# A change to a kernel

A Trainium2 kernel in Tile for eight cores. Each change is traced through the code before it is run; then its result is given, and at the end why.

## The inputs

From the reference program:

~~~python
kernel_name = 'mk_adj_resnorm_d2_adj_r2_b83687'
~~~

The reference program's inputs, by name, type and shape, before any split over the cores:

~~~text
x: bfloat16 [16, 512, 128]
adj: bfloat16 [16, 512, 512]
L0_gnn_w_se: bfloat16 [3, 128]
L0_gnn_b_se: bfloat16 [3]
L0_gnn_conv1_w: bfloat16 [128, 128, 1]
L0_gnn_bn1_g: bfloat16 [128]
L0_gnn_bn1_b: bfloat16 [128]
L0_gnn_bn1_m: bfloat16 [128]
L0_gnn_bn1_v: bfloat16 [128]
L0_gnn_conv2_w: bfloat16 [128, 128, 17]
L0_gnn_bn2_g: bfloat16 [128]
L0_gnn_bn2_b: bfloat16 [128]
L0_gnn_bn2_m: bfloat16 [128]
L0_gnn_bn2_v: bfloat16 [128]
L0_gnn_w_msg: bfloat16 [128, 128]
L0_gnn_b_msg: bfloat16 [128]
L0_gnn_w_ih: bfloat16 [384, 256]
L0_gnn_b_ih: bfloat16 [384]
L0_gnn_w_hh: bfloat16 [384, 128]
L0_gnn_b_hh: bfloat16 [384]
L1_gnn_W: bfloat16 [128, 128]
L1_gnn_bW: bfloat16 [128]
L1_gnn_wai: bfloat16 [1, 128]
L1_gnn_bai: bfloat16 [1]
L1_gnn_waj: bfloat16 [1, 128]
L1_gnn_baj: bfloat16 [1]
~~~

## The kernel

This version passes the check below. Parts that the changes do not touch are left out, as marked.

~~~python
import concourse.tile as tile
from concourse import bass, mybir
from concourse.libnrt import ArmIdentity, fabric_of
AF = mybir.ActivationFunctionType
OP = mybir.AluOpType
ET = mybir.EngineType
BF = mybir.dt.bfloat16
I16 = mybir.dt.int16
F32 = mybir.dt.float32
F32R = mybir.dt.float32r
ALL = ("core_a", "core_b", "hbm")
NB, N, D, TAPS, PAD = 2, 512, 128, 17, 8
MASK_NEG, SINK_NEG = -9000000000000000.0, -1000000000.0
def input_shard_spec():
    return {"x": (ALL, None, None), "adj": (ALL, None, None)}
class Bank:
    def __init__(self, shape, dt, name):
        self.shape, self.dt, self.name = shape, dt, name
        self.users, self.ap, self.spare = 0, None, 0
class Step:
    def __init__(self, ways, reads, writes, bias, lag):
        self.tilt, self.hold, self.pick = 0, 0, -1
        self.ways, self.reads, self.writes, self.bias, self.lag = ways, reads, writes, bias, lag
        self.eng, self.cost, self.fn = ways[0]
        self.deps, self.succ = {}, []
        self.banks = [k for k in reads if isinstance(k, Bank)]
class Plan:
    LAT = {("PE", "PE"): 0, ("V", "V"): 127, ("A", "A"): 142, ("G", "G"): 98, ("G", "V"): 80, ("V", "G"): 190, ("V", "A"): 128,
           ("A", "V"): 152, ("A", "G"): 70, ("V", "PE"): 150, ("A", "PE"): 155}
    def __init__(self):
        self.steps, self.seen_w, self.seen_r, self.bias = [], {}, {}, 0
    def add(self, ways, reads=(), writes=(), lag=0):
        s = Step(ways, list(reads), list(writes), self.bias, lag)
        for k in s.reads:
            for w in self.seen_w.get(k, ()):
                s.deps[w] = True
        for k in s.writes:
            for r in self.seen_r.get(k, ()):
                s.deps[r] = True
            if isinstance(k, Bank):
                for w in self.seen_w.get(k, ()):
                    s.deps[w] = True
        for k in s.reads:
            self.seen_r.setdefault(k, []).append(s)
        for k in s.writes:
            if isinstance(k, Bank):
                self.seen_w[k] = [s]
                self.seen_r[k] = []
            else:
                self.seen_w.setdefault(k, []).append(s)
        for k in set(s.reads + s.writes):
            if isinstance(k, Bank):
                k.users += 1
        s.deps.pop(s, None)
        self.steps.append(s)
        return s
    def lat(self, a, b):
        return a.lag + self.LAT.get((a, b), 200 if a == "PE" else 170 if b == "PE" else 140)
    def order(self, arrivals, engine_free):
        steps = self.steps
        for s in steps:
            s.succ = []
        for s in steps:
            for d in s.deps:
                d.succ.append(s)
        for s in reversed(steps):
            s.rank = s.cost + max([s.lag + self.LAT.get((s.eng, t.eng), 150) + t.rank for t in s.succ], default=0)
        for s in steps:
            s.prio = s.rank + s.bias + s.tilt
            s.at = {}
            s.base = max([arrivals[k] for k in s.reads if k in arrivals], default=0)
            s.left = len(s.deps)
        left = {}
        for s in steps:
            for k in set(s.reads + s.writes):
                if isinstance(k, Bank):
                    left[k] = left.get(k, 0) + 1
        free_at, banks, where, ticks, reader = dict(engine_free), [0] * 8, {}, {}, {}
        todo = [s for s in steps if not s.left]
        out, end_all = [], 0
        while todo:
            best = None
            for s in todo:
                need = [k for k in s.writes if isinstance(k, Bank) and k not in where]
                t0 = 0
                if need:
                    ok = [b for b in banks if b is not None]
                    if len(ok) <= max(k.spare for k in need):
                        continue
                    t0 = min(ok)
                way = None
                for w in s.ways if s.pick < 0 else s.ways[s.pick:s.pick + 1]:
                    t = max(t0, s.base, s.at.get(w[0], 0), free_at[w[0]])
                    for k in s.banks:
                        if k in reader and reader[k][0] != w[0]:
                            t = max(t, reader[k][1] + 140)
                    if way is None or t + w[1] < way[0] + way[1][1]:
                        way = (t, w)
                key = (way[0] + s.hold, -s.prio)
                if best is None or key < best[0]:
                    best = (key, s, need, way)
            assert best, "no bank can be freed"
            _, s, need, (t, w) = best
            got = []
            for k in need:
                i = min((b, i) for i, b in enumerate(banks) if b is not None)[1]
                banks[i] = None
                where[k] = i
                got.append((k, i))
            cost = w[1]
            if w[0] == "PE":
                tick = int((t + 1906) // 3413)
                cost *= 1.0 if ticks.get(tick - 1, 0) > 1570 else 1.62
                ticks[tick] = ticks.get(tick, 0) + w[1]
            end = t + cost
            free_at[w[0]] = end
            for k in s.banks:
                if k not in reader or reader[k][1] < end:
                    reader[k] = (w[0], end)
            end_all = max(end_all, end)
            out.append((s, w, t, got))
            todo.remove(s)
            for u in s.succ:
                for x in u.ways:
                    u.at[x[0]] = max(u.at.get(x[0], 0), end + s.lag + self.LAT.get((w[0], x[0]), 200 if w[0] == "PE" else 170 if x[0] == "PE" else 140))
                u.left -= 1
                if not u.left:
                    todo.append(u)
            for k in set(s.reads + s.writes):
                if isinstance(k, Bank):
                    left[k] -= 1
                    if not left[k]:
                        banks[where[k]] = end + 190
        assert len(out) == len(steps), "unplaced steps"
        return end_all, out
    def emit(self, order, alloc):
        for s, w, t, got in order:
            for k, i in got:
                k.ap = alloc(k, i)
            w[2]()
GH = "nmpT{}"
YH = "n{}"
GATE = (0, 0)
ONE_S = (1, 1)
ADD_M = (1, 1)
HALF = (1, 1)
ON_PE = (0, 1)
BIAS_Z = (0, 1)
SPLIT_Y = (0, 0)
TILT = []
HOLD = []
PICK = []
GATHERS = [[(0, 4)], [(0, 2), (2, 4)]]
def kernel(tc, ins, outs):
    nc = tc.nc
    V, S, T, G = nc.vector, nc.scalar, nc.tensor, nc.gpsimd
    out = outs[0]
    PIECES = 3
    with tc.sbuf_pool(name="const", bufs=1) as cp, tc.psum_pool(name="banks", bufs=1) as pp:
        def const(shape, dt, name):
            return cp.tile(shape, dt, name=name)
        land = const([128, 8, NB, 512], BF, "land")
        with tc.collective(replica_groups=[list(range(8))], shared_outs=[land[:]], sems=PIECES) as cc, \
                tc.manual_schedule():
            body(tc, nc, V, S, T, G, ins, out, const, pp, land, cc)
def body(tc, nc, V, S, T, G, ins, out, const, pp, land, cc):
    idle = const([128, 512], BF, "idle")
    V.memset(idle[:], 0.0)
    ident = const([128, 128], BF, "ident")
    ones = const([128, 128], BF, "ones")
    V.memset(ones[:], 1.0)
    G.affine_select(out=ident[:], in_=ones[:], compare_op=OP.is_equal, fill=0.0, base=0,
                    pattern=[[-1, 128]], channel_multiplier=1)
    xN = const([128, NB, 4, D], BF, "xN")
    wse = const([3, D], BF, "wse")
    vB = const([4, D], BF, "vB")
    vD = const([4, D], BF, "vD")
    vC = const([9, D], BF, "vC")
    c1N = const([128, D], BF, "c1N")
    c2N = const([128, D * TAPS], BF, "c2N")
    adjN = const([128, NB, 4, N], BF, "adjN")
    wihN = const([128, 3, 2 * D], BF, "wihN")
    whhN = const([128, 3, D], BF, "whhN")
    wmN = const([128, D], BF, "wmN")
    WN = const([128, D], BF, "WN")
    bmrow = const([128, D], BF, "bmrow")
    bab = const([128, 2], BF, "bab")
    V.memset(bmrow[:], 0.0)
    V.memset(bab[:], 0.0)
    ld = nc.sync.dma_start
    bnv = ["bn1_v", "bn2_v", "bn1_g", "bn2_g", "bn1_m", "bn2_m", "bn1_b", "bn2_b"]
    def tokens(src):
        return src.rearrange("(h p k) d -> p h k d", h=2, k=2)
    def tiles(dst):
        return dst.rearrange("p (h k) d -> p h k d", h=2)
    def row(q, t, i, name):
        q(out=t[i:i + 1, :], in_=ins["L0_gnn_" + name][None, :])
    ld(out=tiles(xN[:, 0]), in_=tokens(ins["x"][0]))
    ld(out=wse[:], in_=ins["L0_gnn_w_se"][:, :])
    ld(out=tiles(xN[:, 1]), in_=tokens(ins["x"][1]))
    ld(out=tiles(adjN[:, 0]), in_=tokens(ins["adj"][0]))
    for i in range(3):
        row(ld, vB, i, bnv[i])
    row(G.dma_start, vB, 3, bnv[3])
    ld(out=c1N[:], in_=ins["L0_gnn_conv1_w"].rearrange("o i k -> o (i k)"))
    ld(out=c2N[:], in_=ins["L0_gnn_conv2_w"].rearrange("o i k -> o (i k)"))
    ld(out=wmN[:], in_=ins["L0_gnn_w_msg"][:, :])
    ld(out=bmrow[0:1], in_=ins["L0_gnn_b_msg"][None, :])
    ld(out=wihN[:], in_=ins["L0_gnn_w_ih"].rearrange("(g p) i -> p g i", p=128))
    ld(out=whhN[:], in_=ins["L0_gnn_w_hh"].rearrange("(g p) i -> p g i", p=128))
    ld(out=tiles(adjN[:, 1]), in_=tokens(ins["adj"][1]))
    ld(out=WN[:], in_=ins["L1_gnn_W"][:, :])
    for i in range(4):
        row(G.dma_start, vD, i, bnv[4 + i])
    nhalf = const([128, 4], F32, "nhalf")
    V.memset(nhalf[:], -0.5)
    warm = const([128, 4], F32, "warm")
    S.activation(warm[:], nhalf[:], AF.Exp)
    share = const([128, 128], BF, "share")
    V.memset(share[:], 1.0 / 128)
    root = const([128, 2], BF, "root")
    V.memset(root[0:64], 0.07177734375 / 64)
    V.memset(root[64:128], ((4e-5 * D) ** 0.5 - 0.07177734375) / 64)
    Wrep = const([128, 96], BF, "Wrep")
    V.memset(Wrep[:], 0.0)
    hpad = const([128, NB, 2, 266], BF, "hpad")
    V.memset(hpad[:, :, :, 0:4], 0.0)
    V.memset(hpad[:, :, :, 260:], 0.0)
    zS = [const([128, 4, 129], BF, f"zS{b}") for b in range(NB)]
    wide = [const([128, 4, N + 1], F32, f"wd{b}") for b in range(NB)]
    R = [const([96, 512], F32R, f"R{b}") for b in range(NB)]
    L = [const([96, 512], F32R, f"L{b}") for b in range(NB)]
    for b in range(NB):
        V.memset(zS[b][:, :, 128:129], 1.0)
        V.memset(wide[b][:, :, 512:513], -SINK_NEG)
        if not b:
            V.memset(R[b][32:64].bitcast(F32), -1.0)
            V.memset(L[b][0:32].bitcast(F32), -1.0)
    cen = const([128, 128], BF, "cen")
    cenm = const([128, 128], BF, "cenm")
    plan = Plan()
    def dcost(n, x=1.0):
        return 65 + n / 0.96 / x
    def acost(n, aps=0, sb=0):
        return (93 if sb else 51) + 0.833 * n + 93 * aps
    def dve(n, fn, r, w, x=1.0):
        plan.add([("V", dcost(n, x), fn)], r, w)
    def act(n, fn, r, w, aps=0, sb=0):
        plan.add([("A", acost(n, aps, sb), fn)], r, w)
    def pool(cost, fn, r, w, lag=0):
        plan.add([("G", cost, fn)], r, w, lag)
    def pe(n, fn, r, w):
        plan.add([("PE", 0.514 * n, fn)], r, w)
    def evac(n, dst, src, r, w, x=1.0):
        plan.add([("V", dcost(n, x), lambda: V.tensor_copy(dst, src())), ("A", acost(n), lambda: S.copy(dst, src()))], r, w)
    def either(n, fn, r, w, x=1.0):
        plan.add([("V", dcost(n, x), lambda: fn(V)), ("G", (2.2 if x > 1 else 2.4) * n + 30, lambda: fn(G))], r, w)
    def mm(bank, sub, lhsT, rhs, start, stop, n, r):
        pe(n, lambda: T.matmul(sub(bank.ap), lhsT=lhsT, rhs=rhs, start=start, stop=stop, skip_group_check=True),
           r, [bank])
    def load_vc():
        for k, (dst, src) in enumerate(((vC[0:3, :], ins["L0_gnn_b_ih"].rearrange("(g p) -> g p", p=128)),
                                        (vC[3:6, :], ins["L0_gnn_b_hh"].rearrange("(g p) -> g p", p=128)),
                                        (vC[6:7, :], ins["L1_gnn_wai"][:, :]), (vC[7:8, :], ins["L1_gnn_waj"][:, :]),
                                        (vC[8:9, :], ins["L1_gnn_bW"][None, :]), (bab[0:1, 0:1], ins["L1_gnn_bai"][None, :]),
                                        (bab[0:1, 1:2], ins["L1_gnn_baj"][None, :]))):
            pool(500, lambda dst=dst, src=src: G.dma_start(out=dst, in_=src), [], ["vC" if k < 5 else "bab"], 2000)
    def stay_warm():
        for k in range(4):
            p = Bank([128, 512], F32, f"warm{k}")
            p.spare = 2
            mm(p, whole, idle[:, 0:128], idle[:], True, True, 512, ["warm"])
    def warm_up():
        p = Bank([128, 512], F32, "warmps")
        for k in range(4):
            mm(p, whole, idle[:, 0:128], idle[:], True, True, 512, [])
    whole = lambda ap: ap[:]
    xT = [const([128, 512], BF, f"xT{b}") for b in range(NB)]
    msg = [const([128, 4, 128], BF, f"msg{b}") for b in range(NB)]
    wmT = const([128, 128], BF, "wmT")
    def tposes(bank, srcs, r, n=128, k=128):
        def go():
            for i, s in enumerate(srcs):
                T.transpose(bank.ap[:, i] if len(srcs) > 1 else bank.ap[:], s, ident[0:k, 0:k])
        pe(n * len(srcs), go, r, [bank])
    def x_front(b):
        p = Bank([128, 4, 128], BF, f"xTp{b}")
        tposes(p, [xN[:, b, j] for j in range(4)], [f"x{b}"])
        evac(512, xT[b][:], lambda: p.ap[:].rearrange("p j q -> p (j q)"), [p], [f"xT{b}"], 2)
    def wse_prep():
        p = Bank([128, 3], BF, "wsep")
        tposes(p, [wse[:]], ["wse"], 3, 3)
        dve(9, lambda: V.tensor_copy(Wrep[:].rearrange("c (k w) -> c k w", w=32)[:, :, 0:3],
                                     p.ap[:].unsqueeze(1).broadcast_to([128, 3, 3])), [p], ["Wrep"])
    def sim(b):
        p2 = Bank([96, 512], F32, f"SS{b}")
        if ONE_S[b]:
            p = p2
        else:
            p = Bank([64, 512], F32, f"S{b}")
            mm(p, whole, Wrep[:, 0:64], xT[b][:], True, True, 512, ["Wrep", f"xT{b}"])
        mm(p2, whole, Wrep[:], xT[b][:], True, True, 512, ["Wrep", f"xT{b}"])
        h = 0.5 ** 0.5
        act(512, lambda: S.activation(R[b][0:32], p.ap[0:32], AF.Square, scale=h), [p], [f"RL{b}"])
        act(512, lambda: S.activation(L[b][32:64], p.ap[32:64], AF.Square, scale=h), [p], [f"RL{b}"])
        evac(512, R[b][64:96], lambda: p2.ap[64:96], [p2], [f"RL{b}"])
        evac(512, L[b][64:96], lambda: p2.ap[64:96], [p2], [f"RL{b}"])
    def wm_prep():
        p = Bank([128, 128], BF, "wmp")
        tposes(p, [wmN[:]], ["wm"])
        evac(128, wmT[:], lambda: p.ap[:], [p], ["wmT"], 2)
    bmb = const([128, 128], BF, "bmb")
    def bm_prep():
        p = Bank([128, 128], F32, "bmp")
        mm(p, whole, ones[:], bmrow[:], True, True, 128, ["bm"])
        evac(128, bmb[:], lambda: p.ap[:], [p], ["bmb"])
    def message(b):
        p = Bank([128, 4, 128], F32, f"msgp{b}")
        def go():
            if not ADD_M[b]:
                T.matmul(p.ap[:], lhsT=ones[:], rhs=bmrow[:].unsqueeze(1).broadcast_to([128, 4, 128]),
                         start=True, stop=False, skip_group_check=True)
            for j in range(4):
                T.matmul(p.ap[:, j], lhsT=xT[b][:, 128 * j:128 * j + 128], rhs=wmT[:], start=(ADD_M[b] and j == 0),
                         stop=(j == 3), skip_group_check=True)
# ... lines 326 to 343 left out
                def go(i=i, pa=pa, h=h):
                    for j in range(4):
                        T.transpose(pa.ap[:, i, j], adjN[:, b, j].rearrange("p (h q k) -> p h k q", h=2, k=2)[:, h, i],
                                    ident[:])
# ... lines 348 to 390 left out
            def go(p=pw, k0=k0, kn=kn):
                for k in range(kn):
                    T.matmul(p.ap[:, k], lhsT=c2v[:, k0 + k], rhs=dg2[:], start=(k == 0), stop=True,
                             skip_group_check=True)
# ... lines 395 to 400 left out
    PARTS = [[(0, 256), (256, 512)] if HALF[b] else [(0, 512)] for b in range(NB)]
    def conv(b):
# ... lines 403 to 417 left out
        ue, to = [const([128, 256], F32, f"{nm}{b}") for nm in ("ue", "to")]
# ... lines 419 to 426 left out
        either(256, lambda o: o.tensor_tensor(hp(ve[:]), xk[:, 0], hp(ue[:]), OP.add), [f"ue{b}", f"xT{b}"], [f"ve{b}"])
        every = [f"xcT{b}{t}" for t in range(len(PARTS[b]))]
        plan.add([("V", dcost(256, 4) + 63, lambda: V.tensor_scalar(ck[:, 0], hp(ve[:]), bi[:, 1:2], 0.0, OP.add, OP.max)),
                  ("A", acost(256, 1, 1), lambda: S.activation(ck[:, 0], hp(ve[:]), AF.Relu, bias=bi[:, 1:2]))],
                 [f"ve{b}", "bi"], every)
        for t, (lo, hi) in enumerate(PARTS[b]):
            conv_part(b, t, lo // 2, hi // 2, mix, t2, vo, ck)
    def conv_part(b, t, lo, hi, mix, t2, vo, ck):
        n = hi - lo
        q = Bank([128, n], F32, f"cs{b}{t}")
        for a in range(9):
            lhsT, key = (wsum[:, a], "wsum") if a < 8 else (w2T[:, 16], "w2T4")
            mm(q, whole, lhsT, mix[:, a + lo:a + hi], a == 0, a == 8, n, [key, f"mix{b}"])
        dve(n + 64, lambda: V.scalar_tensor_tensor(vo[:, lo:hi], q.ap[:], bi[:, 1:2], t2[:, lo:hi], OP.add, OP.add),
            [q, "bi", f"t2{b}"], [f"vo{b}{t}"])
        dst = ck[:, 1, lo // 128:hi // 128]
        src = vo[:, lo:hi].rearrange("d (h p) -> d h p", p=128)
        plan.add([("V", dcost(n, 4), lambda: V.tensor_scalar(dst, src, 0.0, None, OP.max)),
                  ("A", acost(n, 0, 1), lambda: S.activation(dst, src, AF.Relu))], [f"vo{b}{t}"], [f"xcT{b}{t}"])
    wihT = const([128, 2, 3, 128], BF, "wihT")
    whhT = const([128, 3, 128], BF, "whhT")
    WT = const([128, 128], BF, "WT")
# ... lines 449 to 491 left out
        def go():
            T.matmul(p3.ap[:, 0:128], lhsT=bWrep[:], rhs=cen[:], start=True, stop=True, skip_group_check=True)
            T.matmul(p3.ap[:, 128:130], lhsT=bWrep[:], rhs=cb[:, 6:8], start=False, stop=False, skip_group_check=True)
            T.matmul(p3.ap[:, 128:130], lhsT=ones[:], rhs=bab[:], start=False, stop=True, skip_group_check=True)
# ... lines 496 to 502 left out
    SQ = float(D) ** 0.5
    def gru(b):
        tiles_ = [const([128, 512], BF, f"{nm}{b}") for nm in ("tr", "tz", "q", "zm", "w", "n", "e", "wq", "x3")]
        x3 = tiles_[-1]
        plan.add([("V", dcost(512, 4), lambda: V.tensor_scalar(x3[:], xT[b][:], 3.0, None, OP.mult)),
                  ("G", 1452, lambda: G.tensor_scalar(x3[:], xT[b][:], 3.0, None, OP.mult))], [f"xT{b}"], [f"x3{b}"])
        for t, (lo, hi) in enumerate(PARTS[b]):
            gru_part(b, t, lo, hi, *tiles_)
    def gru_part(b, u, lo, hi, tr, tz, q, zm, w, n, e, w0, x3):
        c, N_, B = slice(lo, hi), hi - lo, f"{b}{u}"
        for dst, name, g in ((tr, "r", 0), (tz, "z", 1)):
            p = Bank([128, N_], F32, f"{name}{B}")
# ... lines 515 to 529 left out
            def wpool():
                G.tensor_tensor(w0[:, c], tz[:, c], xT[b][:, c], OP.mult)
                G.tensor_tensor(w[:, c], w0[:, c], x3[:, c], OP.add)
# ... lines 533 to 548 left out
        for h in range(lo // 256, hi // 256):
            K = f"{b}{h}"
            py = Bank([128, 2, 129], F32, f"y{K}")
            for k, (src, key, wt) in enumerate(terms):
                def go(src=src, wt=wt, k=k, py=py, h=h):
                    for i in range(2):
                        c0 = 256 * h + 128 * i
                        T.matmul(py.ap[:, i, 0:128], lhsT=src[:, c0:c0 + 128], rhs=wt[:], start=(i == 0 and k == 0),
                                 stop=(k == len(terms) - 1), skip_group_check=True)
                    if not k:
                        T.matmul(py.ap[:, :, 128], lhsT=ones[:], rhs=root[:], start=False, stop=True,
                                 skip_group_check=True)
                pe(256 if k else 300, go, [key, "cen", "cenm", YH.format(B)] if k < len(terms) - 1 else [key], [py])
            ss, r = [const([128, 2], F32, f"{nm}{K}") for nm in ("ss", "rb")]
            for i in range(2):
                junk = const([128, 129], BF, f"junk{K}{i}")
                act(129, lambda i=i, junk=junk, ss=ss, py=py: S.activation(junk[:], py.ap[:, i], AF.Square, scale=1 / SQ,
                                                                          accum_out=ss[:, i:i + 1]), [py], [f"ss{K}"], 1)
            pool(664, lambda r=r, ss=ss: G.tensor_tensor(r[:], ss[:], nhalf[:, 0:2], OP.pow), [f"ss{K}"], [f"rb{K}"])
            def onact(h=h, r=r, py=py):
                for i in range(2):
                    S.activation(x1[b][:, 2 * h + i], py.ap[:, i, 0:128], AF.Copy, scale=r[:, i:i + 1])
            plan.add([("V", dcost(256), lambda h=h, r=r, py=py: V.tensor_tensor(
                          x1[b][:, 2 * h:2 * h + 2], py.ap[:, :, 0:128], r[:].unsqueeze(2).broadcast_to([128, 2, 128]), OP.mult)),
                      ("A", 2 * acost(128, 1), onact)], [py, f"rb{K}"], [f"x1{K}"])
            pt = Bank([128, 2, 128], BF, f"x1Tp{K}")
            tposes(pt, [x1[b][:, 2 * h + i] for i in range(2)], [f"x1{K}"])
            evac(256, x1T[b][:, 256 * h:256 * h + 256], lambda pt=pt: pt.ap[:].rearrange("p a b -> p (a b)"), [pt],
                 [f"x1T{b}{h}"], 2)
    negm = [const([128, 4, N], BF, f"negm{b}") for b in range(NB)]
    yo = [land[:, 0, b].rearrange("p (j d) -> p j d", j=4) for b in range(NB)]
    def mask(b):
        for j in range(4):
            plan.add([("G", 1880, lambda j=j: G.tensor_scalar(negm[b][:, j], adjN[:, b, j], 0.0, MASK_NEG, OP.is_le, OP.mult)),
                      ("V", dcost(512, 4), lambda j=j: V.tensor_scalar(negm[b][:, j], adjN[:, b, j], 0.0, MASK_NEG,
                                                                       OP.is_le, OP.mult))], [f"adj{b}"], [f"ng{b}{j}"])
    def attn(b):
        vjx, vix, cx, kj, ki, kc = vj8, vi8, C8, "vj8", "vi8", "C8"
        X1T = [f"x1T{b}0", f"x1T{b}1"]
        def natural(sub, lhsT, r, start, stop):
            for h in range(2):
                mm(sub, lambda ap, h=h: ap[:, 256 * h:256 * h + 256], lhsT,
                   x1T[b][:, 256 * h:256 * h + 256].rearrange("d (k p) -> d p k", k=2), start and not h, stop, 256,
                   r + ([f"x1T{b}{h}"] if start else X1T))
        ajb = Bank([128, 512], F32, f"ajb{b}")
        natural(ajb, vjx[:], [kj], True, True)
        ajS = const([128, 512], BF, f"ajS{b}")
        evac(512, ajS[:], lambda: ajb.ap[:], [ajb], [f"ajS{b}"])
        ajL = const([128, 512], BF, f"ajL{b}")
        if not ON_PE[b]:
            plan.add([("V", dcost(512, 4), lambda: V.tensor_scalar(ajL[:], ajS[:], 0.25, None, OP.mult)),
                      ("A", acost(512, 0, 1), lambda: S.activation(ajL[:], ajS[:], AF.Copy, scale=0.25)),
                      ("G", 1452, lambda: G.tensor_scalar(ajL[:], ajS[:], 0.25, None, OP.mult))], [f"ajS{b}"], [f"ajL{b}"])
        pai = Bank([128, 4], F32, f"ai{b}")
        def go():
            for j in range(4):
                T.matmul(pai.ap[:, j:j + 1], lhsT=x1T[b][:, 128 * j:128 * j + 128], rhs=vix[:], start=(j == 0),
                         stop=(j == 3), skip_group_check=True)
        pe(200, go, [ki] + X1T, [pai])
        ai = const([128, 4], F32, f"aiS{b}")
        dve(66, lambda: V.tensor_scalar(ai[:], pai.ap[:], cx[:], None, OP.add), [pai, kc], [f"ai{b}"])
        for h in range(2):
            pz = Bank([128, 2, 128], F32, f"zz{b}{h}")
            def goz(pz=pz, h=h):
                for j in range(2):
                    c0 = 256 * h + 128 * j
                    T.matmul(pz.ap[:, j], lhsT=x1T[b][:, c0:c0 + 128], rhs=WT[:], start=(j == 0),
                             stop=(j == 1), skip_group_check=True)
                if BIAS_Z[b]:
                    T.matmul(pz.ap[:], lhsT=share[:], rhs=bWb[:].unsqueeze(1).broadcast_to([128, 2, 128]), start=False,
                             stop=True, skip_group_check=True)
            pe(512 if BIAS_Z[b] else 256, goz, ["WT", f"x1T{b}{h}"] + ["bWb"] * BIAS_Z[b], [pz])
            zd = zS[b][:, 2 * h:2 * h + 2, 0:128]
            if BIAS_Z[b]:
                evac(256, zd, lambda pz=pz: pz.ap[:], [pz], [f"zS{b}"])
            else:
                dve(256, lambda pz=pz, zd=zd: V.tensor_tensor(zd, pz.ap[:], bWb[:].unsqueeze(1).broadcast_to([128, 2, 128]), OP.add),
                    [pz, "bWb"], [f"zS{b}"])
        for h in range(2):
            K = f"{b}{h}"
            mx, den, ss, rb = [const([128, 2], F32, f"{nm}{K}") for nm in ("mx", "den", "ssb", "rrb")]
            ws, sk = wide[b][:, 2 * h:2 * h + 2], const([128, 2, 514], BF, f"pr{K}")
            for i in range(2):
                j = 2 * h + i
                rl = const([128, 512], BF, f"rl{K}{i}")
                plan.add([("V", dcost(512, 4) + 63, lambda rl=rl, j=j: V.tensor_scalar(rl[:], ajS[:], ai[:, j:j + 1], 0.0, OP.add, OP.max)),
                          ("A", acost(512, 1, 1), lambda rl=rl, j=j: S.activation(rl[:], ajS[:], AF.Relu, bias=ai[:, j:j + 1])),
                          ("G", 1961, lambda rl=rl, j=j: G.tensor_scalar(rl[:], ajS[:], ai[:, j:j + 1], 0.0, OP.add, OP.max))],
                         [f"ajS{b}", f"ai{b}"], [f"rl{K}{i}"])
                if ON_PE[b]:
                    pm = Bank([128, 512], F32, f"pm{K}{i}")
                    pm.spare = 1
                    mm(pm, whole, ident[:], negm[b][:, j], True, False, 512, [f"ng{b}{j}"] + X1T)
                    natural(pm, vj2[:], ["vj2"], False, True)
                    key, low = pm, lambda pm=pm: pm.ap[:]
                else:
                    nm = const([128, 512], BF, f"nm{K}{i}")
                    either(512, lambda o, nm=nm, j=j: o.tensor_tensor(nm[:], negm[b][:, j], ajL[:], OP.add),
                           [f"ng{b}{j}", f"ajL{b}"], [f"nm{K}{i}"], 2)
                    key, low = f"nm{K}{i}", lambda nm=nm: nm[:]
                dve(524, lambda i=i, ws=ws, mx=mx, rl=rl, low=low: V.tensor_tensor_reduce(
                    ws[:, i, 0:512], rl[:], low(), scale=-1.0, scalar=-SINK_NEG, op0=OP.add, op1=OP.min,
                    accum_out=mx[:, i:i + 1]), [f"rl{K}{i}", key], [f"mx{K}{i}", f"w{K}{i}"])
                act(512, lambda i=i, ws=ws, mx=mx, sk=sk: S.activation(sk[:, i, 0:513], ws[:, i], AF.Exp, scale=-1.0,
                                                                           bias=mx[:, i:i + 1]),
                    [f"w{K}{i}", f"mx{K}{i}"], [f"pr{K}{i}"], 1, 1)
            po = Bank([128, 2, 129], F32, f"po{K}")
            pt = Bank([128, 2, 4, 128], BF, f"pt{K}")
            y = const([128, 2, 129], F32, f"y2{K}")
            for i in range(2):
                def gop(pr=sk[:, i, 0:512], pt=pt, i=i):
                    for jm in range(4):
                        T.transpose(pt.ap[:, i, jm], pr.rearrange("p (h q k) -> p h k q", h=2, k=2)[:, jm // 2, jm % 2], ident[:])
                pe(512, gop, [f"pr{K}{i}"], [pt])
                pT = const([128, 4, 128], BF, f"pT{K}{i}")
                evac(512, pT[:], lambda pt=pt, i=i: pt.ap[:, i], [pt], [f"pT{K}{i}"], 2)
                def gov(pT=pT, po=po, i=i):
                    for jm in range(4):
                        T.matmul(po.ap[:, i], lhsT=pT[:, jm], rhs=zS[b][:, jm], start=(i == 0 and jm == 0),
                                 stop=(jm == 3), skip_group_check=True)
                pe(516, gov, [f"pT{K}{i}", f"zS{b}"], [po])
            dve(8, lambda den=den, po=po, sk=sk: V.tensor_tensor(den[:], po.ap[:, :, 128], sk[:, :, 512], OP.add),
                [po, f"pr{K}0", f"pr{K}1"], [f"den{K}"])
            dve(8, lambda den=den, y=y: V.tensor_scalar(y[:, :, 128], den[:], (1e-5 * D) ** 0.5, None, OP.mult),
                [f"den{K}"], [f"dd{K}"])
            if SPLIT_Y[b]:
                dx = const([128, 2, 128], F32, f"dx{K}")
                either(256, lambda o, dx=dx, den=den, h=h: o.tensor_tensor(
                    dx[:], x1[b][:, 2 * h:2 * h + 2], den[:].unsqueeze(2).broadcast_to([128, 2, 128]), OP.mult),
                    [f"den{K}", f"x1{K}"], [f"dx{K}"])
                dve(256, lambda y=y, dx=dx, po=po: V.tensor_tensor(y[:, :, 0:128], po.ap[:, :, 0:128], dx[:], OP.add),
                    [po, f"dx{K}"], [f"y2{K}0", f"y2{K}1"])
            for i in range(2):
                j = 2 * h + i
                if not SPLIT_Y[b]:
                    dve(190, lambda y=y, i=i, j=j, po=po, den=den: V.scalar_tensor_tensor(
                        y[:, i, 0:128], x1[b][:, j], den[:, i:i + 1], po.ap[:, i, 0:128], OP.mult, OP.add),
                        [po, f"den{K}", f"x1{K}"], [f"y2{K}{i}"])
                junk = const([128, 129], F32, f"junkb{K}{i}")
                plan.add([("A", acost(129, 1, 1), lambda y=y, i=i, ss=ss, junk=junk: S.activation(
                               junk[:], y[:, i], AF.Square, scale=1 / SQ, accum_out=ss[:, i:i + 1])),
                          ("V", dcost(137), lambda y=y, i=i, ss=ss, junk=junk: V.tensor_tensor_reduce(
                               junk[:], y[:, i], y[:, i], scale=1.0 / D, scalar=0.0, op0=OP.mult, op1=OP.add,
                               accum_out=ss[:, i:i + 1]))], [f"y2{K}{i}", f"dd{K}"], [f"ss2{K}"])
            pool(664, lambda ss=ss, rb=rb: G.tensor_tensor(rb[:], ss[:], nhalf[:, 0:2], OP.pow), [f"ss2{K}"], [f"rrb{K}"])
            def yact(y=y, rb=rb, h=h):
                for i in range(2):
                    S.activation(yo[b][:, 2 * h + i], y[:, i, 0:128], AF.Copy, scale=rb[:, i:i + 1])
            plan.add([(e, c, lambda y=y, rb=rb, h=h, o=o: o.tensor_tensor(
                yo[b][:, 2 * h:2 * h + 2], y[:, :, 0:128], rb[:].unsqueeze(2).broadcast_to([128, 2, 128]), OP.mult))
                for e, c, o in (("V", 337, V), ("G", 570, G))] + [("A", 2 * acost(128, 1, 1), yact)],
                [f"rrb{K}", f"y2{K}0", f"y2{K}1"], [f"yo{K}"])
        for n, (lo, hi) in enumerate(GATHERS[b]):
            pool(400, lambda n=n, lo=lo, hi=hi: gather(b, lo, hi, n + sum(len(g) for g in GATHERS[:b])),
                 [f"yo{b}{h}" for h in range(2) if lo <= 2 * h < hi], [f"sent{b}{n}"], 2500)
            plan.add([("Q", 728 * (hi - lo), lambda: None)], [f"sent{b}{n}"], [f"stored{b}{n}"])
    def gather(b, lo, hi, piece):
        src = yo[b][:, lo:hi].rearrange("p j d -> p (j d)")
        lnd = land[:, :, b, D * lo:D * hi]
        dst = out.rearrange("(r b) (h p k) d -> b h p r (k d)", b=NB, h=2, k=2)[b]
        fab = fabric_of("TRN2")
        everyone = [ArmIdentity(k, n=128) for k in range(128)]
        by_logical = {a.logical: a for a in everyone}
        sem = cc.sems[piece]
        for arm in tc.SwitchCoreId(engines=[ET.Pool, ET.SP], n=128):
            rank = arm.logical % 8
            base = arm.logical - rank
            r0 = by_logical[base].pa
            mask = lambda a: fab.get_dma_mask(a.pa.rid, int(a.pa.se_id), r0.rid, int(r0.se_id))
            if rank:
                cc.remote_dma(lnd[:, rank], src, remote_sem=sem, pid=r0.pnc,
                              routing_id=r0.rid, dma_engine_mask=mask(arm))
            else:
                inc = sum(bin(mask(by_logical[base + r])).count("1") for r in range(1, 8))
                cc.wait_entry_barrier(synchronizes=[])
                cc.wait_inc(sem, inc, acquire=[lnd[:, 1:]])
                for h in range(lo // 2, hi // 2):
                    nc.sync.dma_start(out=dst[h], in_=land[:, :, b, 256 * h:256 * h + 256])
    warm_up()
    plan.bias = -20000
    plan.add([("V", 541, lambda: V.memset(R[1][32:64].bitcast(F32), -1.0)),
              ("G", 600, lambda: G.memset(R[1][32:64].bitcast(F32), -1.0))], [], ["RL1"])
    plan.add([("V", 541, lambda: V.memset(L[1][0:32].bitcast(F32), -1.0)),
              ("G", 600, lambda: G.memset(L[1][0:32].bitcast(F32), -1.0))], [], ["RL1"])
    for o, src, x, op, r, w in ((cen, ident, -1.0 / 128, OP.add, [], "cen"), (cenm, cen, -1.0, OP.mult, ["cen"], "cenm")):
        plan.add([("V", 103, lambda o=o, src=src, x=x, op=op: V.tensor_scalar(o[:], src[:], x, None, op)),
                  ("G", 420, lambda o=o, src=src, x=x, op=op: G.tensor_scalar(o[:], src[:], x, None, op))], r, [w])
    plan.bias = 30000
    for b in range(NB):
        x_front(b)
    wse_prep()
    wm_prep()
    if any(ADD_M):
        bm_prep()
    conv_prep()
    load_vc()
    gate_prep()
    attn_prep()
    for b in range(NB):
        plan.bias = 30000 * (1 - b)
        sim(b)
        message(b)
        nmp(b)
        conv(b)
        gru(b)
        plan.bias = 0 * (1 - b)
        mask(b)
        attn(b)
    plan.bias = -90000
    stay_warm()
    arrivals = dict(x0=2400, wse=2400, x1=3150, adj0=4750, vB=4780, c1=4980, c2=6750, wm=6950, bm=6950, wih=7550, whh=8100, adj1=9650, W=9850, warm=2400, vD=6800, vC=9900)
    engine_free = dict(V=2050, A=1500, G=4150, PE=550, Q=0)
    for s, t, h, k in zip(plan.steps, TILT, HOLD, PICK):
        s.tilt, s.hold, s.pick = t, h, k
    plan.arrv, plan.efv = arrivals, engine_free
    best = plan.order(arrivals, engine_free)
    plan.emit(best[1], lambda k, i: pp.tile(k.shape, k.dt, name=k.name, tag=f"bank{i}"))
    return best
~~~

## The check

Each version is built for the chip and then run in the instruction-level simulator with its race detector on. The run must end, and the outputs must be finite and agree with the reference within bounds. A version can fail by a data race, a semaphore race, a deadlock, NaN or inf, wrong values, a read of memory that it has not written, or a refusal by the build. The simulator fills memory that was never written with NaN and refuses most reads of bytes that still belong to an earlier tile. Tile gives a tile its slot at its first write; tiles of one tag take their slots in the order in which the code first writes them, while other ready work may be reordered; a deadlock over slots is found when the kernel is built.

## Change 1, to the kernel above

~~~diff
--- before.py
+++ after.py
@@ -147,20 +147,20 @@
 ON_PE = (0, 1)
 BIAS_Z = (0, 1)
 SPLIT_Y = (0, 0)
-TILT = []
-HOLD = []
-PICK = []
-GATHERS = [[(0, 4)], [(0, 2), (2, 4)]]
+TILT = [238251, 238579, 767972, 661070, 694934, 553851, 612187, 608256, 193334, 557079, 190911, 224678, 88343, 557315, 703310, 217568, 693206, 635018, 846810, 575004, 556629, 634520, 680816, 580270, 705788, 571911, 579500, 746376, 676322, 551605, 694467, 216830, 688925, 558888, 690686, 200571, 696912, 230332, 691797, 146487, 683791, 488872, 734687, 736636, 660981, 636988, 642881, 495502, 693794, 178717, 694596, 87169, 41002, 690964, 476520, 690127, 251251, 217652, 514125, 483839, 460871, 580867, 79450, 735684, 203327, 264469, 253815, 81115, 756018, 655943, 205543, 213202, 495093, 868693, 222599, 344470, 614635, 206153, 695008, 577040, 69717, 722822, 704397, 702143, 73139, 698415, 679674, 684537, 222219, 581178, 824383, 685071, 864542, 695547, 219984, 56885, 681448, 692701, 238896, 85982, 635703, 586513, 702955, 65038, 729345, 692215, 681114, 687151, 688764, 691635, 683424, 845562, 675293, 689544, 696040, 688220, 686516, 851032, 693290, 692540, 683521, 846266, 69795, 257051, 195732, 487961, 635885, 532780, 684161, 677537, 842967, 647030, 677541, 649443, 677891, 689617, 636249, 573274, 478303, 681927, 249302, 681921, 680856, 647317, 649525, 852811, 650698, 640245, 95138, 194097, 554649, 690340, 650403, 170930, 640785, 735082, 638266, 634577, 641869, 651017, 259233, 561693, 586190, 633883, 658052, 691871, 165476, 648049, 186372, 175681, 607240, 731242, 638746, 104396, 548446, 73208, 72440, 690969, 651839, 626487, 659368, 247957, 731546, 168400, 717960, 728602, 578516, 579632, 190554, 168311, 850567, 168651, 629242, 725389, 580396, 753028, 640028, 644604, 644662, 103770, 62610, 199369, 645732, 584281, 86818, 778480, 249709, 194843, 473299, 90939, 97799, 51727, 229578, 156059, 736920, 644241, 104195, 263239, 597032, 107732, 235216, 697468, 599696, 734642, 250799, 400842, 494124, 76682, 489686, 750025, 195783, 465679, 154141, 463449, 78593, 152743, 78464, 540845, 107037, 98199, 98177, 74684, 249755, 73375, 354210, 73795, 698447, 160766, 79772, 484724, 217481, 744896, 402962, 214457, 492948, 112425, 501529, 444592, 240522, 541029, 107030, 103447, 390211, 0, 0, 736320, 690191, 264870, 611134, 243113, 556624, 224948, 226097, 486381, 97631, 192055, 674418, 625750, 107564, 759654, 283705, 91133, 225570, 714316, 720044, 718106, 731452, 293591, 623933, 190330, 662958, 221791, 481278, 689861, 874648, 130260, 518755, 719102, 874185, 777787, 719399, 666440, 761185, 758765, 142884, 639609, 489633, 487070, 317474, 212065, 827264, 316810, 50681, 98868, 90490, 360913, 233849, 476818, 137574, 91258, 645285, 51867, 825441, 641906, 218603, 668382, 202531, 51419, 319733, 92922, 69412, 477178, 625594, 358357, 37227, 61134, 121630, 625954, 456459, 213797, 69108, 69577, 596342, 122299, 397390, 720236, 692254, 215347, 175646, 389074, 692995, 358192, 192480, 60055, 586351, 335725, 622289, 624675, 205919, 693538, 96005, 837698, 67907, 243848, 262194, 819618, 236237, 255134, 252513, 154175, 461579, 732884, 692177, 366259, 218037, 362416, 693260, 786600, 775418, 777936, 591378, 733835, 622429, 99097, 644115, 229829, 198452, 135187, 477856, 697615, 238764, 819761, 148944, 211996, 196616, 78059, 616919, 136180, 603138, 538953, 783212, 475263, 862853, 730242, 666746, 246306, 417294, 71686, 482635, 764397, 759400, 463415, 621674, 69827, 88971, 203974, 863104, 697460, 621056, 460298, 546635, 251115, 124100, 570644, 478561, 156658, 202511, 717318, 718444, 66827, 76183, 700998, 542515, 701491, 96512, 470783, 193620, 74862, 463469, 244113, 69587, 720084, 646307, 860379, 621000, 249554, 420926, 485764, 162563, 216289, 625650, 125882, 626632, 106093, 103537, 73820, 626050, 196825, 542524, 543227, 84731, 388863, 543740, 391720, 636762, 614379, 448931, 784556]
+HOLD = [0, 199, -37, 0, -339, 610, 0, -22, -340, 552, 0, 93, 6, -374, 0, 172, 0, 0, 274, -327, 0, -243, 44, -358, 0, 0, -207, 84, 0, 4, 0, -346, -8, 0, 30, -343, 79, 427, 142, 87, -87, 254, 327, 413, 352, 0, 0, 0, -60, 0, 149, 0, 0, 173, 46, -6, 0, 0, -350, -84, 0, 511, -1500, -1500, -20, 96, -185, 461, 22, 0, 194, -93, 0, 0, -51, 0, 455, -52, 71, -40, 0, 562, 273, -11, 325, 371, 327, 0, 0, 0, 42, 78, 521, 77, 402, 0, -176, 160, -349, 95, 104, 409, 401, -1500, 504, 29, 687, 84, 0, 0, 142, 0, -71, 164, 0, 0, 0, -355, -29, 100, 0, -150, -292, 0, 0, 211, 0, 0, -246, -250, -453, -97, -51, 0, 98, -43, 0, 0, 0, -820, -323, -457, 91, -239, 0, 71, 0, -323, 0, -57, -57, -1500, -178, 0, 815, -1452, -889, -588, 0, -1500, 0, 193, 0, -1401, -266, -422, -257, 0, -366, 269, 53, 0, 0, -190, 0, -18, 502, -1500, -430, -250, 187, -1500, -89, -158, 355, -1500, 288, -300, -77, -1500, -327, -54, -548, 81, 0, 0, 53, -446, -227, 0, -109, -3, 223, 0, 467, 186, 0, -305, 0, 1267, -19, 235, 1120, -175, 337, 0, 354, 1212, 399, 185, -257, 64, -284, 0, -36, 366, 207, 0, 0, 484, 356, 152, -379, 75, 989, -189, 107, 380, -240, 0, 0, -43, 582, 192, 70, -282, 253, -225, -135, 372, 299, 417, 0, 0, 216, 0, 324, 103, 390, -47, 0, 0, 0, 0, 0, 0, 287, 0, 0, 57, 360, -237, 0, 381, -2, -248, 269, 1125, 201, -331, 562, 1168, 0, 13, 186, -1158, -281, -126, 351, -175, 0, 0, -242, 1133, 385, 432, 65, 209, -311, 0, -232, 74, 369, -102, 357, 304, 377, 253, 0, 0, -34, 243, 0, -475, -243, 0, 0, -250, 0, 864, 462, -164, 0, 380, 15, 0, -68, 0, -286, 1369, 1011, 558, 330, -273, 0, -133, 0, 171, 0, -161, 0, -112, 422, -259, 0, -262, 213, 0, 0, 0, -273, -373, 0, 0, 171, 0, 526, 353, 204, -57, 133, 427, 0, -118, -514, 357, 0, -310, 281, 0, -176, -224, -223, 200, -241, 0, -79, -12, -23, 334, 0, 475, 0, 0, -140, -715, 0, 38, 59, -97, 437, -832, 0, 0, 0, 0, 0, -30, 7, 168, -71, 113, -4, -34, 536, 711, 583, -990, 59, 279, 216, 2, 534, 350, 0, 0, 330, 571, 592, 552, 490, 0, 0, 0, 140, 0, 135, -62, 0, 594, 202, 59, 0, -295, 0, 0, -393, -289, -77, 1070, 1467, 193, 0, 0, -387, 475, 297, 454, 448, 514, 156, 0, 0, -431, -288, 85, -656, -289, 598, 228, 0, 435, 97, 0, 244, 805, 582, 596]
+PICK = [-1, -1, -1, -1, 1, 1, -1, 0, -1, -1, -1, 1, -1, -1, -1, 1, -1, 0, -1, -1, -1, -1, -1, -1, -1, -1, -1, -1, -1, 0, -1, 1, -1, 0, -1, 1, -1, 0, -1, 1, -1, -1, -1, -1, -1, -1, -1, -1, -1, 0, -1, -1, -1, -1, 1, -1, -1, -1, -1, -1, -1, -1, 0, -1, -1, 0, -1, -1, -1, 1, -1, -1, -1, -1, -1, -1, -1, 1, -1, -1, 1, -1, -1, -1, -1, -1, -1, -1, -1, -1, -1, -1, -1, -1, -1, -1, -1, -1, -1, -1, -1, 1, -1, -1, 1, -1, -1, -1, -1, -1, -1, -1, -1, -1, -1, -1, -1, -1, -1, -1, -1, -1, -1, -1, -1, 1, -1, -1, -1, -1, -1, -1, -1, -1, -1, -1, -1, -1, -1, -1, -1, -1, -1, -1, -1, -1, -1, -1, -1, 0, 0, -1, -1, -1, -1, -1, -1, -1, -1, -1, -1, -1, -1, -1, -1, -1, -1, -1, 0, -1, -1, -1, -1, -1, 0, -1, 1, -1, -1, -1, -1, -1, -1, -1, -1, -1, -1, 0, 0, -1, -1, -1, -1, -1, -1, -1, -1, -1, -1, -1, 0, -1, -1, -1, 1, 0, 1, -1, -1, -1, 0, -1, -1, -1, -1, -1, -1, -1, 1, -1, -1, 1, 1, -1, -1, -1, 0, -1, -1, 1, -1, -1, -1, -1, -1, -1, 0, -1, 1, -1, 0, -1, -1, 0, -1, -1, -1, -1, -1, -1, -1, 0, -1, -1, -1, -1, -1, -1, 0, -1, 1, -1, -1, -1, -1, -1, -1, -1, -1, -1, -1, -1, 1, -1, -1, -1, -1, -1, -1, -1, -1, -1, -1, -1, -1, -1, -1, -1, -1, -1, -1, -1, -1, 1, -1, -1, 1, -1, -1, -1, -1, -1, -1, -1, -1, -1, -1, -1, -1, -1, -1, -1, -1, -1, 1, -1, -1, 1, 1, 0, -1, -1, -1, -1, -1, -1, -1, -1, -1, -1, -1, -1, -1, -1, -1, -1, -1, -1, -1, -1, -1, 0, -1, -1, -1, -1, -1, -1, -1, -1, -1, -1, -1, 0, 1, -1, -1, -1, -1, -1, -1, -1, -1, -1, -1, -1, 1, -1, 1, -1, -1, -1, -1, -1, -1, -1, -1, -1, -1, -1, 1, -1, -1, -1, -1, -1, -1, -1, -1, -1, -1, -1, 0, -1, -1, 1, -1, 0, -1, -1, -1, 1, -1, -1, -1, -1, -1, 1, 0, -1, -1, -1, -1, -1, 2, -1, -1, -1, -1, -1, -1, 0, -1, -1, -1, -1, -1, -1, -1, 1, -1, 1, -1, -1, -1, -1, -1, -1, -1, -1, -1, -1, -1, -1, -1, -1, -1, 0, -1, -1, -1, -1, -1, -1, -1, 0, -1, 1, -1, 1, -1, -1, -1, -1, -1, -1, -1, -1]
+GATHERS = [[(0, 2), (2, 4)], [(0, 2), (2, 4)]]
 def kernel(tc, ins, outs):
     nc = tc.nc
     V, S, T, G = nc.vector, nc.scalar, nc.tensor, nc.gpsimd
     out = outs[0]
-    PIECES = 3
+    PIECES = 4
     with tc.sbuf_pool(name="const", bufs=1) as cp, tc.psum_pool(name="banks", bufs=1) as pp:
         def const(shape, dt, name):
             return cp.tile(shape, dt, name=name)
         land = const([128, 8, NB, 512], BF, "land")
-        with tc.collective(replica_groups=[list(range(8))], shared_outs=[land[:]], sems=PIECES) as cc, \
+        with tc.collective(replica_groups=[list(range(8))], shared_outs=[land[:]], sems=2 * PIECES) as cc, \
                 tc.manual_schedule():
             body(tc, nc, V, S, T, G, ins, out, const, pp, land, cc)
 def body(tc, nc, V, S, T, G, ins, out, const, pp, land, cc):
@@ -700,8 +700,9 @@
                 [f"rrb{K}", f"y2{K}0", f"y2{K}1"], [f"yo{K}"])
         for n, (lo, hi) in enumerate(GATHERS[b]):
             pool(400, lambda n=n, lo=lo, hi=hi: gather(b, lo, hi, n + sum(len(g) for g in GATHERS[:b])),
-                 [f"yo{b}{h}" for h in range(2) if lo <= 2 * h < hi], [f"sent{b}{n}"], 2500)
+                 [f"yo{b}{h}" for h in range(2) if lo <= 2 * h < hi], [f"sent{b}{n}"], 2600)
             plan.add([("Q", 728 * (hi - lo), lambda: None)], [f"sent{b}{n}"], [f"stored{b}{n}"])
+    sent = {}
     def gather(b, lo, hi, piece):
         src = yo[b][:, lo:hi].rearrange("p j d -> p (j d)")
         lnd = land[:, :, b, D * lo:D * hi]
@@ -716,8 +717,12 @@
             r0 = by_logical[base].pa
             mask = lambda a: fab.get_dma_mask(a.pa.rid, int(a.pa.se_id), r0.rid, int(r0.se_id))
             if rank:
-                cc.remote_dma(lnd[:, rank], src, remote_sem=sem, pid=r0.pnc,
+                cc.remote_dma(lnd[:, rank], src, remote_sem=sem, local_sem=cc.sems[4 + piece], pid=r0.pnc,
                               routing_id=r0.rid, dma_engine_mask=mask(arm))
+                sent.setdefault(rank, []).append((cc.sems[4 + piece], bin(mask(arm)).count("1"), src))
+                if len(sent[rank]) == 4:
+                    for done, n, read in sent[rank]:
+                        cc.wait_inc(done, n, acquire_for_writing=[read], block_collective=True)
             else:
                 inc = sum(bin(mask(by_logical[base + r])).count("1") for r in range(1, 8))
                 cc.wait_entry_barrier(synchronizes=[])
~~~

### Trace

1. The hunks, in order.
   - The empty `TILT`, `HOLD` and `PICK` become long lists.
   - `GATHERS[0]` goes from `[(0, 4)]` to `[(0, 2), (2, 4)]`, which touches slices of `land` and a semaphore index.
   - `PIECES` goes from 3 to 4.
   - `sems=PIECES` becomes `sems=2 * PIECES`, so 8 semaphores.
   - The lag of the gather step goes from 2500 to 2600, and a dict `sent` is added.
   - `remote_dma` gains `local_sem=cc.sems[4 + piece]`, and senders append to `sent[rank]` and, at length four, run `cc.wait_inc(..., acquire_for_writing=[read], block_collective=True)`.

2. Does a `PICK` entry name a way that a step lacks? In `order`, `s.ways[s.pick:s.pick + 1]` would be empty, `way` would stay None and `way[0]` would raise. The steps are counted from the front. `warm_up()` adds four PE steps (0-3, picks -1). Step 4 is the `R[1]` memset (pick 1, G) and step 5 the `L[1]` memset (pick 1, G). Steps 6 and 7 are `cen` and `cenm` (-1, 0). Step 8 is a PE transpose (-1) and 9 its evac (-1); 10 and 11 are the same for batch 1 (-1, 1). Steps 12 and 13 are in `wse_prep` (-1, -1). Steps 14 and 15 are in `wm_prep` (-1, 1), and 16 and 17 in `bm_prep` (-1, 0). Every non-negative pick lands on a step with two ways.

3. The same test from the back. The last four steps are `stay_warm` (PE), and before them come gather, Q, gather, Q for batch 1: eight entries of -1. The list ends `0, -1, 1, -1, 1` and then eight times -1. Read backwards, `yo11` has pick 1 (G), the `pow` step -1, the second square 1 (V), the `y2` step -1 and the first square 0 (A). This fits. Front and back both align, so the list was made for this step count, including the two extra steps of the new `GATHERS[0]`. The middle includes steps of partly omitted functions (attn_prep, conv, conv_prep, gate_prep, gru_part, message, nmp), which are not judged.

4. Can the new ordering break a data dependency? `TILT` enters only `s.prio` and `HOLD` only `key`. A step enters `todo` only when `u.left` reaches 0, that is, after every producer in `deps` has been placed. `emit` follows `out`, so each producer is emitted before its reader. Printed keys checked:
   - `gov` reads `pT{K}{i}` and `zS{b}`, the latter with both writers listed.
   - The `den` step reads `po` and both `pr{K}` keys, which cover `sk[:, :, 512]`.
   - The square reads `y2{K}{i}` and `dd{K}`, which cover column 128.
   - The `yo` step reads `rrb{K}` and both `y2` keys.
   - `cenm` reads `cen`.

   A step with a missing key could be exposed by a new order; no step so exposed appears in the printed part.

5. PSUM. A bank is reused only when `left[k]` is 0, after all its users stand in `out`, so its next tile is first written behind them in emission order. Matmuls into one `Bank` are chained, since `add` gives each writer a dependency on the earlier writers and readers of that Bank. Hence `start=True` on `i == 0` still runs before `start=False`: in `gov`, `po` gets i=0 and then i=1. The Trainium skill's PSUM page says that the first flagged matmul clears the written bits of the bank in the quadrants written; keeping the group's order is what that demands. Different tiles have different `bank{i}` tags while live.

6. Could the assertion "no bank can be freed" fire? With `spare` 1 on `pm` and 2 on the warm banks, an unlucky priority could in principle hold all eight banks. The full order cannot be run by hand here. The lists fit the step count exactly, which suggests that they came from runs of `order` itself. This stays a small residual risk.

7. Engine choice. Way 1 of the `RL1` memsets is G on SBUF. The other ways with G beside a way of another engine in the printed code (`mask`, `rl`, `ajL`, `yo`, `x3`, `cen`, `cenm`, `either`) use SBUF operands only. The `evac` of a Bank has only V and A. No pick can put PSUM on GpSimd, because a pick only selects among listed ways.

8. Pieces. `n + sum(len(g) for g in GATHERS[:b])` gives 0 and 1 for b=0, and 2 and 3 for b=1. Remote semaphores are 0-3 and local ones `4 + piece`, 4-7. With 8 allocated, no index is out of range and no two uses share one. For b=0, `lnd = land[:, :, 0, D*lo:D*hi]` is columns 0-255, then 256-511, disjoint. Each call's `for h in range(lo // 2, hi // 2)` stores one half, h=0 then h=1, from the same columns. The gather step waits for `yo{b}{h}` with `lo <= 2*h < hi`: yo00 for (0,2), yo01 for (2,4). The source is covered.

9. The receiver. `inc` sums the mask bits of ranks 1-7 and each piece's `sem` receives just that from seven senders. The wait acquires `lnd[:, 1:]`, then the DMA reads `land[:, :, b, 256*h:256*h+256]`, the same columns, with rank 0's own part at index 0. Batch 1 took this form before the change with the same arithmetic.

10. The local waits. For rank 3, the four gather calls are meant to append entries with semaphores 4-7 in emission order, and the fourth waits for all. The count is `bin(mask(arm)).count("1")`, one per DMA engine in the mask, the same unit as `inc`. Each local semaphore gets one transfer. The sends were all issued before the waits, so the waits need no later instruction of the same core; nor does rank 0's progress depend on them. No cycle.

11. Does `len(sent[rank]) == 4` hold at the fourth gather? The loop is `SwitchCoreId(..., n=128)`, and `rank = arm.logical % 8` is shared by sixteen arms. If one trace walks all 128 arms, the first gather already gives `sent[3]` sixteen entries. The arm that makes the fourth entry would then wait four times on `sems[4]`, whose increments cover one such wait, and the other arms would get no wait. The group that is run has eight cores. If these are the first eight arms in the walk, they hold no local wait at all, only increments that nobody waits for. If one trace yields only the running core's arm, step 10 stands. The printed code does not settle which.

12. Consequence for a walk over all arms. In the first eight arms, sends and receives match the earlier form, and `yo` is never rewritten, so no data is at risk. What remains is a local increment that could be unordered with the closing of the collective, a semaphore race if the checker counts it, or a hang if the run used the fourth-entry arms. Neither is certain.

13. Weighing. Schedules, banks, slices and semaphore indices close. The riskiest access is the send from `yo` with its local semaphore; for a single-arm trace the line that closes it is `cc.wait_inc(done, n, acquire_for_writing=[read], block_collective=True)`. The keying of `sent` by rank leaves a semaphore race as the likeliest failure and a hang next. The forecast is a pass.

Verdict before the run: it passes the check (chance of passing: 70 in 100).

### Result

The version failed with a semaphore race.

~~~text
concourse.bass_interp.WorkerRaceCondition: Worker process crashed during simulation: 2 (exit code 1), 7 (exit code 1)
Worker 2 raised bass_rust.SemaphoreRace: Pool (I-4423) clears semaphore 105:collective_4_88 from 16 to 0 but is not ordered after these increments of it, which may then land after it:
Pool (I-1208) (incremented it to 16)
(The other workers' errors are in this exception's `raised`, and on stderr.)
~~~

## Trying a fix

Steps 11 and 12 found this fault: `sent` is keyed by `rank`. Worker 2's Pool clear I-4423 takes semaphore 105, `collective_4_88`, likely `cc.sems[4]`, from 16 to 0 with no wait for I-1208's increment. Keying by `arm.logical` gives each arm its four waits.

~~~diff
--- before.py
+++ after.py
@@ -720,7 +720,7 @@
                 cc.remote_dma(lnd[:, rank], src, remote_sem=sem, local_sem=cc.sems[4 + piece], pid=r0.pnc,
                               routing_id=r0.rid, dma_engine_mask=mask(arm))
-                sent.setdefault(rank, []).append((cc.sems[4 + piece], bin(mask(arm)).count("1"), src))
-                if len(sent[rank]) == 4:
-                    for done, n, read in sent[rank]:
+                sent.setdefault(arm.logical, []).append((cc.sems[4 + piece], bin(mask(arm)).count("1"), src))
+                if len(sent[arm.logical]) == 4:
+                    for done, n, read in sent[arm.logical]:
                         cc.wait_inc(done, n, acquire_for_writing=[read], block_collective=True)
             else:
~~~

Each sending arm now reaches length four only at its fourth gather, so Pool waits once on each of its four local semaphores before the closing clear. The sends are already issued, so no cycle appears. The main risk is the count: if the local increment is always 16 while the mask names fewer engines, the wait is short and the race stays. Padding of rank 0's arm at the join is a smaller risk. Chance of passing: 80 in 100.

The patched version passed the check.

The pass confirms that keying `sent` by `arm.logical` supplies the missing order, with the mask's bit count enough on each local semaphore; the patched version was not run on a chip. "gives each arm its four waits" is too wide: arm 0 sends nothing and gets none. The patch cures the fault. Pool's wait for the sends to end is what it costs. Leaving out `local_sem` and the waits would give up part of the change.

## Why change 1 failed

A core runs its own arm alone, and on the collective's semaphores the end of a Tile kernel waits only for counts that were announced. The `SwitchCoreId` loop builds all 128 arms, so the shared dict gave arms 1 to 7 an increment without a `cc.wait_inc`. Before the change no `local_sem` existed to be cleared.

On a chip this is expected to do no harm to the data sent that the printed lines show, since `yo` is not rewritten after its send.

The trace in hindsight. Step 11 reached the place, `if len(sent[rank]) == 4:`, and correctly saw that the first eight arms would hold "only increments that nobody waits for". It then left open whether one trace walks every arm, and step 12 called the race not certain.

The printed code points to the answer: the loop passes `engines=[ET.Pool, ET.SP], n=128`, and its body branches with a Python `if rank` on `arm.logical`, as a build that holds every arm would. The repair confirms it: if a trace gave only one arm, keying by `rank` or by `arm.logical` would behave alike.

Step 10 was false. It took the four entries to come from four gather calls on `sems[4]` to `sems[7]`. For rank 3 they come from logical 3, 11, 19 and 27 of the first gather, all on that gather's slot. Later appends pass four and never match again, so the three later slots are announced in no arm. The hang that step 12 allowed needs a core in arms 25 to 31, which eight cores do not run. The patched version has neither fault. The schedule steps 2 to 7 were not what failed.

To carry over. When a change collects state in a Python dict inside a `SwitchCoreId` loop, walk the arms as the build does and check that each arm that issues a send with a `local_sem` also gets the wait for it.
